# A change to a kernel

A Trainium2 kernel in raw Bass. Each change is traced through the code before it is run; then its result is given, and at the end why.

## The inputs

From the reference program:

~~~python
kernel_name = 'mk_prb_d1_jaxref_r8_0222c1'
~~~

The reference program's inputs, by name, type and shape:

~~~text
L0_attn_q_input: float32 [4, 512, 256]
L0_attn_Wq: float32 [256, 256]
L0_attn_bq: float32 [256]
L0_attn_Wk: float32 [16, 256]
L0_attn_bk: float32 [16]
L0_attn_Wv: float32 [16, 256]
L0_attn_bv: float32 [16]
L0_attn_Wo: float32 [256, 256]
L0_attn_bo: float32 [256]
L0_ffn_w_router: float32 [256, 32]
L0_ffn_corr_bias: float32 [32]
L0_ffn_gate_w: float32 [32, 256, 176]
L0_ffn_up_w: float32 [32, 256, 176]
L0_ffn_down_w: float32 [32, 176, 256]
L0_ffn_sh_gate_w: float32 [256, 352]
L0_ffn_sh_up_w: float32 [256, 352]
L0_ffn_sh_down_w: float32 [352, 256]
~~~

## The kernel

This version passes the check below. Parts that the changes do not touch are left out, as marked.

~~~python
from contextlib import ExitStack
import numpy as np
import concourse.bass as bass
from concourse import mybir
F32 = mybir.dt.float32
BF16 = mybir.dt.bfloat16
F16 = mybir.dt.float16
U32 = mybir.dt.uint32
I32 = mybir.dt.int32
ALU = mybir.AluOpType
ACT = mybir.ActivationFunctionType
AX = mybir.AxisListType.X
P = 128
B, T, D = 4, 512, 256
NTOK = B * T
NT = NTOK // P
IT = T // P
KC = D // P
SUB = 2
SR = P // SUB
NH, HD = 16, 16
# ... lines 22 to 24 left out
TOPK = 6
# ... lines 26 to 28 left out
NPB = 3
ORES = (0, 1, 2, 3, 4, 0, 1, 2, 5, 6, 7, 8, 3, 4, 0, 1)
NOB = 9
WCOL = KC * 2 * M + 2 * D
GU = KC * 2 * M
NSLOT = ((NTOK * TOPK) // SR + E - 1 + SUB - 1) // SUB
FULL = NTOK + P
RS = 4
ROUNDS = NSLOT // RS
assert NSLOT % RS == 0
TOKEN = D + E
ROW = TOKEN + 4
# ... lines 41 to 44 left out
ST_GROUP = 4
NG = NH // ST_GROUP
NPX = 4
NXN = 8
NY = 6
# ... lines 50 to 52 left out
QP, KP = (0, 0, 1, 1, 0, 2), (0, 1, 0, 1, 2, 0)
X_CUTS = ((0, 2), (2, 4), (4, 8), (8, 12), (12, 16))
SH = ((0, P), (P, P), (2 * P, 2 * M - 2 * P))
FIRST_LATE = 18
SOON = 1
NPAD = 4
EARLY_ROUTING, EARLY_CLEARS = 10, 18
CLEARED = (NSLOT + NPAD - 1) // NPAD
COPIED = 4
ZEROED = NTOK // (NPAD * P)
INITS = COPIED + SUB * 2 + 2 * (SUB - 1) * ZEROED
NIX = 3
# ... lines 65 to 70 stand in the diff
class Once:
    def __init__(self, eng):
        self.eng, self.top = eng, {}
    def wait_ge(self, sem, value):
        if value > self.top.get(id(sem), 0):
            self.top[id(sem)] = value
            self.eng.wait_ge(sem, value)
class Chain:
    def __init__(self, sem):
        self.sem, self.n = sem, 0
    def mark(self, ins):
        ins.then_inc(self.sem, 1)
        self.n += 1
        return self.n
class Plan:
    def __init__(self):
        self.steps, self.tail, self.nth, self.kinds = [], [], {}, {}
        self.used, self.last_of = {}, [None] * 8
        self.count = [0] * 9
        self.before = {}
# ... lines 91 to 93 left out
    def bank(self, key, *banks, speaker=None):
        self.before[key] = [u for u in dict.fromkeys(self.last_of[k] for k in banks) if u]
        speaker = banks[0] if speaker is None else speaker
        self.count[speaker] += 1
        self.used[key] = (speaker, self.count[speaker])
        for k in banks:
            self.last_of[k] = self.used[key]
def merged(a, b):
    out, j = [], 0
    for i, f in enumerate(a):
        out.append(f)
        upto = len(b) * (i + 1) // len(a)
        out += b[j:upto]
        j = upto
    return out
# ... lines 109 to 113 left out
def max_steps(b):
    if b == 0:
        return [("maxu", b, i, h0, nh, 2) for i, nh in enumerate((4, 2, 1, 1)) for h0 in range(0, NH, nh * 2)]
    return [("maxu", b, i, h0, nh, 1) for g in range(NG) for i, nh in enumerate((4, 2, 1, 1))
            for h0 in range(g * ST_GROUP, (g + 1) * ST_GROUP, nh)]
# ... lines 119 to 129 left out
def load_steps(e0, e1):
    return [("load", e) for e in range(e0, e1)]
def attend_steps(units, streams):
    out, late, due = [], None, []
    for b, groups in units:
# ... lines 135 to 142 left out
        for g in groups:
            for j in range(IT):
# ... lines 145 to 151 left out
                if late is not None:
                    out.append(("PV", *late))
                    if late[2] == IT - 1:
                        due = [[("heads", *late[:2])], []]
                        if late[1] == NG - 1:
# ... lines 157 to 159 left out
            if b + 2 < B:
                out.append(("stack", b + 2, g))
        assert done == [len(s) for _, _, s in fill], (b, done)
    return out + [("PV", *late)] + [s for d in due for s in d] + [("heads", *late[:2])]
def slots_of(j):
    return range(RS * j, RS * (j + 1))
def round_of(j):
# ... lines 167 to 170 left out
    if j == ROUNDS - 1:
        return [("gate_up", a), ("down", j - 1), ("gate_up", b)] + gated + [("down", j)]
    return [("gate_up", a), ("gate_up", b), ("down", j - 1), ("turn", a + 2), ("turn", b + 2)] + gated
def make_plan():
# ... lines 175 to 183 left out
    clears = [("clear", n) for n in range(CLEARED)]
# ... lines 185 to 188 left out
    early = proj_steps((2, KC), (3, KC)) + [("values", 2), ("values", 3), ("sigmoid",)]
    later = gate_steps(1)[7:] + proj_steps((2, 0), (2, 1)) + gate_steps(2) + proj_steps((3, 0), (3, 1))
    others = early + merged(later, routing[:EARLY_ROUTING])
    steps += merged(merged(max_steps(0), others), clears[:EARLY_CLEARS])
    last = gate_steps(3)
    steps += [("clamp", 0)] + last[:2] + [last[3], ("mrows", 0), last[2], ("max_out", 0)] + last[4:] + [("warm",)]
    sends = send_steps(0, NT)
    cuts = [len(sends) * n // 48 for n in (4, 26, 46)]
# ... lines 197 to 210 stand in the diff
    ends = [("load", 24), ("down", B - 1, 0), ("attT", b, 0), ("down", B - 1, 1), ("attT", b, 1),
            *load_steps(25, 27)]
    steps += merged(ends, sends[cuts[2]:]) + attend_steps([(B - 1, range(SOON))], streams)
    steps += [*load_steps(28, 30), ("sa", 0), ("sa", 1), *[("sb", i) for i in range(RS)]]
    tail = attend_steps([(3, range(SOON, NG))], {B - 1: []}) + [("attT", B - 1, 0), ("attT", B - 1, 1)]
    plan = Plan()
    scores = maxes = singles = firsts = 0
    def place(kind, *a):
# ... lines 219 to 223 left out
        elif kind in ("proj1", "values", "gate", "up"):
# ... lines 225 to 231 left out
        elif kind == "sb":
            plan.bank((kind, *a), (2, 3, 0, 1)[a[0]])
        elif kind in ("maxu", "down", "attT", "totals", "ranks", "experts"):
            plan.bank((kind, *a), S_BANKS[singles % 2])
            singles += 1
        elif kind in ("mrows", "heads"):
# ... lines 238 to 246 left out
    for j in range(ROUNDS):
        for what, p in round_of(j):
# ... lines 249 to 252 left out
            elif what == "gate_up":
                for s in range(2):
                    plan.bank(("sb", 2 * p + s), 2 - 2 * (p % 2) + s)
# ... lines 256 to 264 left out
def build(nc, x, first, proj, tables, shared, sdn, wts, out):
    plan = make_plan()
    nth, used, before = plan.nth, plan.used, plan.before
    with ExitStack() as ctx:
        def sb(name, shape, dt=F32):
            return ctx.enter_context(nc.sbuf_tensor(name, shape, dt))
        def sbv(name, shape, dt=F32):
            return sb(name, shape, dt)[tuple(slice(None) for _ in shape)]
        def sem(name):
            return ctx.enter_context(nc.semaphore(name))
        def sems(name, n):
            return [sem(f"{name}{i}") for i in range(n)]
        weights = sb("weights", [P, E * WCOL])
# ... lines 278 to 299 left out
        xnT = sb("xnT", [P, KC, NTOK])
        attT = sb("attT", [P, KC, NTOK])
        first_sb = sb("first_sb", [P, P + 8 + SUB + 1 + E])
        id_sb, col_sb, sub_sb, part_sb, iota_sb = parted(first_sb, ((P,), (8,), (SUB,), (1,), (E,)))
        ecol = sbv("ecol", [P, SUB])
        shared_sb = sb("shared_sb", [P, D + KC * D + KC * 4 * M])
# ... lines 306 to 309 left out
        sdn_sb = sb("sdn_sb", [P, len(SH), D])
# ... lines 311 to 313 left out
        mx = sbv("mx", [P, 2, NH, IT])
# ... lines 315 to 318 left out
        eid = slot_rows[:, SUB * P:SUB * P + NSLOT]
        mpart = sbv("mpart", [P, 2, 3, P], BF16)
        lrec = sbv("lrec", [P, 2, IT, ST_GROUP])
# ... lines 322 to 360 left out
        assert top[0] >= FIRST_LATE * WCOL
        dies = []
        def until(start, *key):
            dies.append((start, top[0], key))
# ... lines 365 to 368 left out
        until(start, "down", 1, IT - 1)
        start = top[0]
        qs = [carve([NH, T], BF16)]
        for g in range(NG):
            dies.append((start + g * ST_GROUP * T // 2, start + (g + 1) * ST_GROUP * T // 2, ("S", 2, g, IT - 1, 0)))
        start = top[0]
        ks = [first_k, carve([T], BF16), carve([T], BF16)]
        xn = carve([NXN, D])
        until(start, "attT", 2, 1)
        start = top[0]
        hidden += [carve([len(SH), T]), last_hidden]
# ... lines 380 to 386 stand in the diff
        k_late = weights[:, K_KEPT * WCOL:K_KEPT * WCOL + T // 2].bitcast(BF16)
        top[0] = LATER * WCOL
        pexp_last = [carve([2, T]) for _ in range(NPX)]
        o_rows = [xn[:, 0:4, :].rearrange("p (a b) d -> p a (b d)", a=2), carve([2, T]),
                  attT[:, 0, 0:2 * T].rearrange("p (a b) -> p a b", a=2)]
        att = [xn[:, 4:8, :]] * (B - 1) + [last_hidden[:, 0:2, :].rearrange("p a (b d) -> p (a b) d", d=D)]
        sgu_flat = sgu_sb.rearrange("p a b -> p (a b)")
        ores = [sgu_flat[:, i * D:(i + 1) * D] for i in range(5)] + [attT[:, 1, i * D:(i + 1) * D] for i in range(4)]
# ... lines 395 to 401 left out
        xg = [stage, slot_view(RS * ROW).rearrange("p (a b) -> p a b", a=RS)]
        xgT = [slot_view(2 * D).rearrange("p (s a b) -> p s a b", s=2, a=KC) for _ in range(2)]
        sg = [slot_view(M) for _ in range(2)]
        hh = [slot_view(3 * P) for _ in range(RS // 2)]
        hT = [v.rearrange("p (a b) -> p a b", a=3) for v in (slot_view(3 * P), v_sb.rearrange("p a b -> p (a b)")[:, 0:3 * P])]
        index = mx.rearrange("p a b c -> p (a b c)")[:, 0:NIX * RS].bitcast(U32).rearrange("p (a b) -> p a b", a=NIX)
        weight = slot_view(NIX * RS * (E + 1)).rearrange("p (a b c) -> p a b c", a=NIX, b=RS)
        assert slot_at[0] <= KC * NTOK
        rows_of_two = [(c, D * i) for c in range(KC) for i in range(IT)]
        ys = [attT[:, c, at:at + D] for c, at in rows_of_two[:NY]]
        second_gu = [attT[:, :, 2 * T:2 * T + 2 * M], sgu_flat[:, 0:GU].rearrange("p (a b) -> p a b", a=KC)]
        first_rest = [v[i * SR:i * SR + MR, 0:D] for v in (bo_sb, first_k.bitcast(F32)) for i in range(2)]
        second_dn = [sgu_flat[:, GU:GU + D], sgu_flat[:, GU + D:GU + 2 * D], attT[:, 1, 2 * D:3 * D], attT[:, 1, 3 * D:4 * D]]
        second_rest = [last_hidden[i * SR:i * SR + MR, 2, c * D:(c + 1) * D] for c in range(2) for i in range(2)]
        bank = ctx.enter_context(nc.psum_tensor("bank", [P, 8, 512], F32))
# ... lines 417 to 424 stand in the diff
        filled, emptied = sems("filled", 8), sems("emptied", 9)
        x_in = sems("x_in", len(X_CUTS))
        first_in, proj_in, tables_in, shared_in, sdn_in = [
            sem(n) for n in ("first_in", "proj_in", "tables_in", "shared_in", "sdn_in")]
        row_out, qk_out, max_in = sems("row_out", 4), sems("qk_out", NPB), sems("max_in", 2)
        stacked = [sems(f"stacked{b}_", NG) for b in range(B)]
        comb_out, init_in, cleared = sem("comb_out"), sem("init_in"), sem("cleared")
        loaded, stored, gathered, added = sem("loaded"), sems("stored", NOB), sems("gathered", 2), sems("added", NY)
        part_in = sems("part_in", 2 * PIECES)
# ... lines 434 to 441 stand in the diff
        high_done, mid_done = sem("high_done"), sem("mid_done")
        rest_done = {"dve": sem("rest_dve"), "pool": sem("rest_pool")}
        low_done = {"dve": sem("low_dve"), "pool": sem("low_pool")}
        clamp_done, mpart_done, pv_done = sem("clamp_done"), sem("mpart_done"), sem("pv_done")
        pairs_ready, gtop_done, masked_ready, mtop_done, selb_ready, comb_ready = [
            sem(n) for n in ("pairs_ready", "gtop_done", "masked_ready", "mtop_done", "selb_ready", "comb_ready")]
        ntile_done, below_ready, below_done, ends_ready, offs_ready = [
            sem(n) for n in ("ntile_done", "below_ready", "below_done", "ends_ready", "offs_ready")]
        slot_experts_done, spread_ready, places_ready, places_done, tokens_ready = [
            sem(n) for n in ("slot_experts_done", "spread_ready", "places_ready", "places_done", "tokens_ready")]
        pad_ready, sigmoid_done, silu_done = [sem(n) for n in ("pad_ready", "sigmoid_done", "silu_done")]
# ... lines 453 to 464 left out
        def is_late(b, g):
            return b == B - 1 and g >= SOON
        def pexp_of(b, g, u):
            return (pexp_last if is_late(b, g) else pexp_later if b else pexp_first)[u % NPX]
        def query_of(b, h):
            return q_late[:, h // 2, h % 2 * T:(h % 2 + 1) * T] if is_late(b, h // ST_GROUP) else qs[b % 2][:, h, :]
        def keys_of(b, g):
            return k_late if is_late(b, g) else ks[b % 3]
        def sums_of(b, g):
            return o_rows[1 if is_late(b, g) else 2 * (b == B - 1)][:, g % 2, :]
        def acc_of(i):
            return i % 2 if i < NSLOT - LAST else 0
        def slot_before(i):
            return next((j for j in range(i - 1, -1, -1) if acc_of(j) == acc_of(i)), None)
        def rows_of(j):
            return xg_d[RS * j * P:RS * (j + 1) * P, :].rearrange("(s p) c -> p s c", p=P)
# ... lines 481 to 487 left out
        def piece(h):
            return slice(h * NT * D // PIECES, (h + 1) * NT * D // PIECES)
# ... lines 490 to 495 left out
        def load_parts(eng, w):
            downs_done(w, ROUNDS - 1)
            for a in (1, 0):
                last = max(i for i in range(NSLOT) if acc_of(i) == a)
                w.wait_ge(added[last % NY], 16 * (last // NY + 1))
                for h in range(0, PIECES, a + 1):
                    for q in range(SUB):
                        eng.dma_start(part_of(a, q)[:, h * D * 2:(h + a + 1) * D * 2],
                                      tokens_of(acc_d[a][q * FULL:(q + 1) * FULL], h, a + 1)).then_inc(part_in[a * PIECES + h], 16)
        def sync_program(eng):
# ... lines 506 to 513 left out
            def split_out(b, c):
# ... lines 515 to 518 left out
                dst = q_d[b, :, c * P:(c + 1) * P, :] if c < KC else k_d[b]
                eng.dma_start(dst.rearrange("a p t -> p a t"), parts_sb[r:r + n, i]).then_inc(qk_out[i], 16)
            def stack(b, g):
                heads = slice(0, NH)
# ... lines 523 to 525 left out
                if b >= 2:
                    heads = slice(g * ST_GROUP, (g + 1) * ST_GROUP)
                    k, n = used["S", b - 2, g, IT - 1, 0]
                    w.wait_ge(filled[k], n)
                if g == 0:
                    for r in range(6):
                        eng.dma_start(ks[b % 3][16 * r:16 * r + 16, :], k_d[b, KP[r]]).then_inc(stacked[b][0], 16)
                for r in range(6):
                    eng.dma_start(qs[b % 2][16 * r:16 * r + 16, heads, :],
                                  q_d[b, QP[r]].rearrange("(d h) t -> d h t", h=NH)[:, heads, :]).then_inc(stacked[b][g], 16)
# ... lines 536 to 546 left out
            def load(n):
                if n == 0:
                    for i in range(NPB):
                        w.wait_ge(qk_out[i], 16 * len(proj_units) // NPB)
                    k, m = used["up", B - 1, len(SH) - 1]
                    w.wait_ge(emptied[k], m)
                    w.wait_ge(pv_done, nth["PV", 0, NG - 1, IT - 1])
                    w.wait_ge(slot_experts_done, 1)
                    w.wait_ge(places_done, 1)
                    w.wait_ge(comb_out, 16)
                    w.wait_ge(init_in, 16 * INITS)
# ... lines 558 to 568 stand in the diff
                k, n = used["down", b, i]
                t, u = b * IT + i, nth["down", b, i] - 1
                w.wait_ge(emptied[k], n)
                eng.dma_start(acc_d[0][t * P:(t + 1) * P, :], ores[ORES[u]]).then_inc(stored[ORES[u]], 16)
            def load_rows(j):
                if j == 1:
                    for n in range(NST):
                        w.wait_ge(sent[n], 16 * TOPK * NT // NST)
                    w.wait_ge(pv_done, nth["PV", B - 1, SOON - 1, IT - 1])
                else:
                    for p in (2 * j - 4, 2 * j - 3):
# ... lines 580 to 586 stand in the diff
                elif kind == "proj3":
                    split_out(*a)
                elif kind == "stack":
                    stack(*a)
                elif kind == "clear":
                    clear(*a)
                elif kind == "copy":
                    r = slice(a[0] * NTOK // COPIED, (a[0] + 1) * NTOK // COPIED)
                    eng.dma_start(acc_d[1][r, :], x[r, :]).then_inc(init_in, 16)
# ... lines 596 to 599 left out
                elif kind == "zero":
                    at = FULL + a[0] // 2 * NPAD * P
                    eng.dma_start(acc_d[a[0] % 2][at:at + NPAD * P, :].rearrange("(p i) c -> p i c", i=NPAD),
                                  pad_sb[:, :, 0:D]).then_inc(init_in, 16)
                elif kind == "combine":
                    w.wait_ge(tokens_ready, 1)
                    w.wait_ge(comb_ready, 1)
                    eng.dma_start(rows_d[:, D:ROW].rearrange("(t p) e -> p t e", p=P), comb).then_inc(comb_out, 16)
                elif kind == "fetch":
                    fetch(*a)
                elif kind == "load":
# ... lines 611 to 628 stand in the diff
                eng.dma_start(tokens_of(out, h), part_of(0, 0)[:, piece(h)]).then_inc(out_done, 16)
            w.wait_ge(out_done, 16 * PIECES)
        def scalar_program(eng):
            w, own = Once(eng), Chain(act_step)
            def load_const(dst, src, done):
                eng.dma_start(dst, src).then_inc(done, 16)
            load_const(first_sb[:, :], first, first_in)
            load_const(proj_sb, proj, proj_in)
            def turned_tokens(g):
                for t in (2 * g, 2 * g + 1):
                    k, n = used["norm", t]
                    w.wait_ge(filled[k], n)
                    eng.copy(xnT[:, :, t * P:(t + 1) * P],
# ... lines 642 to 647 left out
            def split_high(b, c):
# ... lines 649 to 661 left out
                else:
# ... lines 663 to 666 left out
                    eng.copy(vr_sb[0:HD + E, b % 2, :], bank[0:HD + E, k, :]).then_inc(emptied[k], 1)
                w.wait_ge(emptied[k], n)
                w.wait_ge(qk_out[i], 16 * (u // NPB))
                eng.copy(parts_sb[r:r + m, i, 0, :], q3).then_inc(high_done, 1)
            def split_mid(b, c):
# ... lines 672 to 674 left out
                eng.copy(parts_sb[r:r + m, i, 1, :], q32[r:r + m, i, :]).then_inc(mid_done, 1)
            def logits(b):
# ... lines 677 to 680 left out
                eng.copy(scores[:, b * IT:(b + 1) * IT, :], vr[:, :, HD:HD + E]).then_inc(emptied[k], 1)
            def sigmoids():
                k, n = used["values", B - 1]
# ... lines 684 to 697 left out
            def head_rows(b, g):
                at = b * NG + g
                if at >= 2:
                    k2, n2 = used["heads", (at - 2) // NG, (at - 2) % NG]
                    w.wait_ge(filled[k2], n2)
                w.wait_ge(pv_done, nth["PV", b, g, IT - 1])
                eng.copy(sums_of(b, g), bank[:, O_BANK, :]).then_inc(emptied[HEADS_SUM], 1)
            def turned_heads(b, half):
                k, n = used["attT", b, half]
                w.wait_ge(filled[k], n)
                eng.copy(attT[:, :, b * T + half * 2 * P:b * T + (half + 1) * 2 * P].rearrange("p c (i t) -> p i c t", t=P),
                         bank[:, k, :].rearrange("p (i c t) -> p i c t", i=2, c=KC)).then_inc(emptied[k], 1)
            def max_rows(b):
                w.wait_ge(mpart_done, b + 1)
# ... lines 712 to 717 stand in the diff
                m = SH[c][1]
                if u >= 2:
                    k3, n3 = used["up", (u - 2) // len(SH), (u - 2) % len(SH)]
                    w.wait_ge(emptied[k3], n3)
                w.wait_ge(filled[k], n)
                eng.activation(sh_act[0:m, u % 2, :], bank[0:m, k, :], ACT.Silu).then_inc(emptied[k], 1)
            def pair_turned(p):
                k, n = used["sa", p]
                if p >= 2:
                    k2, n2 = used["sb", 2 * (p - 2) + 1]
                    w.wait_ge(filled[k2], n2)
                w.wait_ge(filled[k], n)
                eng.copy(xgT[p % 2], bank[:, k, :].rearrange("p (s a b) -> p s a b", s=2, a=KC)).then_inc(emptied[k], 1)
            def slot_silu(i):
                k, n = used["sb", i]
                if i >= 2:
                    k2, n2 = used["sb", i - 2]
# ... lines 735 to 737 left out
            def pair_turned_hidden(p):
# ... lines 739 to 742 left out
                eng.copy(hT[p % 2], bank[:, k, 0:3 * P].rearrange("p (a b) -> p a b", a=3)).then_inc(emptied[k], 1)
            def slot_scaled(i):
                if i == 0:
                    all_stored(w)
                j, at = i // RS, i % RS // 2 * D
                k, n = used["sd", j, i % 2]
                w.wait_ge(added[i % NY], 16 * (i // NY))
                w.wait_ge(weight_done, j + 1)
                w.wait_ge(filled[k], n)
                eng.activation(ys[i % NY], bank[:, k, at:at + D], ACT.Copy,
                               scale=weight[:, j % NIX, i % RS, E:]).then_inc(emptied[k] if at else scaled_done, 1)
            def first_rows(i):
                if i == 0:
# ... lines 756 to 762 stand in the diff
                first = eng.value_load(erow[0:1, 0, i:i + 1]) & (E - 1)
                rows = slice(i % 2 * SR, i % 2 * SR + MR)
                eng.copy(first_rest[i % RS], weights[rows, bass.ds(first * WCOL + GU + D, D)]).then_inc(first_done, 1)
            def warm():
                eng.activation(lrec[:, 0, 0, 0:1], col_sb[:, 0:1], ACT.Exp, scale=-1.0)
            def take(kind, *a):
                if kind == "norm":
                    turned_tokens(*a)
# ... lines 771 to 781 left out
                elif kind == "masks":
                    w.wait_ge(tables_in, 16)
                    eng.copy(mask_sb, masks32).then_inc(mask_ready, 1)
                elif kind == "values":
                    logits(*a)
                elif kind == "sigmoid":
                    sigmoids()
                elif kind == "warm":
                    warm()
# ... lines 791 to 797 stand in the diff
                    head_rows(*a[:2])
                elif kind == "attT":
                    turned_heads(*a)
                elif kind == "gate":
                    gate(*a)
                elif kind == "max_out":
                    max_rows(*a)
                elif kind == "sa":
                    pair_turned(*a)
                elif kind == "sb":
# ... lines 808 to 848 left out
        def vector_program(eng):
            w, own = Once(eng), Chain(dve_step)
            for i in range(3):
                eng.memset(ks[i][96:128, :], 1.0).then_inc(dve_ready, 1)
# ... lines 853 to 899 left out
            def maximum(b, i, h0, nh, pair):
                k, n = used["maxu", b, i, h0, nh, pair]
                if b >= 2:
                    k2, n2 = used["mrows", b - 2]
# ... lines 904 to 909 left out
            def clamp(b):
                k, n = used[max_steps(b)[-1]]
                w.wait_ge(emptied[k], n)
                eng.tensor_scalar(mx[:, b % 2], mx[:, b % 2], -BIG / 10, -1.0, ALU.max, ALU.mult).then_inc(clamp_done, 1)
            def max_parts(b):
                k, n = used["mrows", b]
                i, rows = b % 2, NH * IT
                w.wait_ge(filled[k], n)
                eng.tensor_copy(mrow[0:rows, 0, :], bank[0:rows, k, 0:P]).then_inc(emptied[k], 1)
                if b >= 2:
                    w.wait_ge(max_in[i], 48)
                w.wait_ge(emptied[k], n)
                own.mark(eng.tensor_copy(mpart[0:rows, i, 0, :], mrow[0:rows, 0, :]))
                w.wait_ge(dve_step, own.n)
                own.mark(eng.tensor_tensor(mrow[0:rows, 1, :], mrow[0:rows, 0, :], mpart[0:rows, i, 0, :], ALU.subtract))
                w.wait_ge(dve_step, own.n)
                own.mark(eng.tensor_copy(mpart[0:rows, i, 1, :], mrow[0:rows, 1, :]))
                w.wait_ge(dve_step, own.n)
                eng.tensor_tensor(mpart[0:rows, i, 2, :], mrow[0:rows, 1, :], mpart[0:rows, i, 1, :],
                                  ALU.subtract).then_inc(mpart_done, 1)
            def heads(b, g):
                k, n = used["heads", b, g]
                s = g % 2
                o4 = bank[:, k, :].rearrange("p (i h c) -> p i h c", i=IT, h=ST_GROUP)
                w.wait_ge(filled[k], n)
                own.mark(eng.tensor_scalar(lrec[:, s], o4[:, :, :, HD], 1.0 / BIG, None, ALU.max))
                w.wait_ge(dve_step, own.n)
                own.mark(eng.reciprocal(lrec[:, s], lrec[:, s]))
                if b == B - 1:
                    k2, n2 = used["down", b, IT - 1]
                    w.wait_ge(filled[k2], n2)
                elif b:
                    k2, n2 = used["attT", b - 1, 1]
                    w.wait_ge(filled[k2], n2)
                w.wait_ge(dve_step, own.n)
                eng.tensor_tensor(att[b][:, :, g * 64:g * 64 + 64].rearrange("p i (h c) -> p i h c", h=ST_GROUP),
                                  o4[:, :, :, 0:HD], lrec[:, s].unsqueeze(3).to_broadcast([P, IT, ST_GROUP, HD]),
                                  ALU.mult).then_inc(emptied[k], 1)
# ... lines 948 to 984 left out
            def expert_numbers():
# ... lines 986 to 988 left out
                eng.tensor_copy(eid, bank[:, k, SUB * P:SUB * P + NSLOT]).then_inc(emptied[k], 1)
# ... lines 990 to 1006 left out
            def with_bias(b, i):
                k, n = used["down", b, i]
                u = nth["down", b, i] - 1
                w.wait_ge(stored[ORES[u]], 16 * ORES[:u].count(ORES[u]))
                if ORES[u] >= 5:
                    k2, n2 = used["down", 1, IT - 1]
# ... lines 1013 to 1015 left out
                eng.tensor_tensor(ores[ORES[u]], bank[:, k, 0:D], bo_sb, ALU.add).then_inc(emptied[k], 1)
            def slot_gated(i):
                k, n = used["sb", i]
                if i >= RS:
                    k2, n2 = used["sc", (i - RS) // 2]
                    w.wait_ge(filled[k2], n2)
                w.wait_ge(silu_done, i + 1)
                tile, s = hh[i // 2 % 2], i % 2
                eng.tensor_tensor(tile[:, s * P:(s + 1) * P], sg[s][:, 0:P], bank[:, k, M:M + P], ALU.mult)
# ... lines 1025 to 1031 stand in the diff
                own.mark(eng.tensor_tensor(weight[:, j % NIX, :, 0:E], iota_sb.unsqueeze(1).to_broadcast([P, RS, E]),
                                           eid[:, RS * j:RS * (j + 1)].unsqueeze(2).to_broadcast([P, RS, E]), ALU.is_equal))
                w.wait_ge(dve_step, own.n)
                own.mark(eng.tensor_tensor(weight[:, j % NIX, :, 0:E], weight[:, j % NIX, :, 0:E],
                                           xg[j % 2][:, :, D:TOKEN], ALU.mult))
                w.wait_ge(dve_step, own.n)
                eng.tensor_reduce(weight[:, j % NIX, :, E], weight[:, j % NIX, :, 0:E], AX, ALU.add).then_inc(weight_done, 1)
            second = {}
            def second_gate_up(i):
                if i == 0:
                    k2, n2 = used["experts",]
                    w.wait_ge(emptied[k2], n2)
                    k2, n2 = used["down", B - 2, IT - 1]
# ... lines 1045 to 1048 left out
                if i >= NCP:
                    k, n = used["sb", i - NCP]
# ... lines 1051 to 1053 left out
            def second_down(i):
                if i >= RS:
                    downs_done(w, i // RS - 1)
                eng.tensor_copy(second_dn[i % RS], weights[:, bass.ds(second[i] * WCOL + GU, D)]).then_inc(second_dn_done, 1)
            def second_down_rest(i):
                if i == 0:
                    k, n = used["down", B - 1, IT - 1]
                    w.wait_ge(filled[k], n)
                if i >= RS:
                    downs_done(w, i // RS - 1)
                rows = slice(i % 2 * SR, i % 2 * SR + MR)
                eng.tensor_copy(second_rest[i % RS], weights[rows, bass.ds(second[i] * WCOL + GU + D, D)]
                                ).then_inc(second_rest_done, 1)
            for kind, *a in plan.steps:
# ... lines 1068 to 1079 left out
                elif kind == "clamp":
                    clamp(*a)
                elif kind == "mrows":
                    max_parts(*a)
                elif kind == "heads":
                    heads(*a)
# ... lines 1086 to 1114 left out
                elif kind == "down":
# ... lines 1116 to 1118 left out
                elif kind == "sb":
                    second_gate_up(a[0] + 2)
                    slot_gated(*a)
            for j in range(ROUNDS):
                early = j == ROUNDS - 1
                for i in slots_of(j)[0:2] if early else slots_of(j) if j else ():
                    if i + 2 < NSLOT:
# ... lines 1126 to 1134 left out
            def merge(h):
                w.wait_ge(part_in[h], 16 * SUB)
                own.mark(eng.tensor_tensor(part_of(0, 0)[:, piece(h)], part_of(0, 0)[:, piece(h)], part_of(0, 1)[:, piece(h)], ALU.add))
                w.wait_ge(halves_done, h + 1)
                w.wait_ge(dve_step, own.n)
                ins = eng.tensor_tensor(part_of(0, 0)[:, piece(h)], part_of(0, 0)[:, piece(h)], part_of(1, 0)[:, piece(h)],
                                        ALU.add)
                if TAIL_ORDER[h // 2] == B - 1:
                    return own.mark(ins)
                ins.then_inc(merged_done, 1)
            def attended(h, summed):
                k, n = used["tail", h % 2]
# ... lines 1147 to 1158 stand in the diff
                attended(h, summed[h % 2])
        def gpsimd_program(eng):
            w, own = Once(eng), Chain(pool_step)
            eng.memset(half_neg, -0.5).then_inc(pool_ready, 1)
            for v, value in ((v_sb, 1.0), (sfc, HUGE), (masked, HUGE), (gsum, HUGE), (comb_flat, 0.0)):
                eng.memset(v, value).then_inc(pool_ready, 1)
            def deviations(g):
                ts = slice(2 * g, 2 * g + 2)
# ... lines 1167 to 1253 left out
            def add(i):
                a, y = acc_of(i), i % NY
# ... lines 1256 to 1260 left out
                if j is not None:
                    w.wait_ge(added[j % NY], 16 * (j // NY + 1))
                if i % RS < 2:
                    w.wait_ge(scaled_done, i // RS * 2 + i % RS + 1)
                else:
                    k, n = used["sd", i // RS, i % 2]
                    w.wait_ge(emptied[k], n)
                eng.indirect_dma_start(
                    out=acc_d[a][:, :], out_offset=bass.IndirectOffsetOnAxis(ap=index[:, i // RS % NIX, i % RS:i % RS + 1], axis=0),
                    in_=ys[y], in_offset=None, compute_op=ALU.add).then_inc(added[y], 16)
            for i in range(NSLOT):
                add(i)
            for h in range(PIECES):
                w.wait_ge(part_in[PIECES + h // 2 * 2], 16 * SUB)
                eng.tensor_tensor(part_of(1, 0)[:, piece(h)], part_of(1, 0)[:, piece(h)], part_of(1, 1)[:, piece(h)],
                                  ALU.add).then_inc(halves_done, 1)
        def tensor_program(eng):
# ... lines 1278 to 1312 left out
            def scores_by_row(b, i, h0, nh, pair):
                key = ("maxu", b, i, h0, nh, pair)
                k, n = used[key]
                wide = (i + 1) * P
                w.wait_ge(stacked[b][0], 16 * 12)
                if b >= 2 and h0 >= ST_GROUP:
                    w.wait_ge(stacked[b][h0 // ST_GROUP], 16 * 6)
                w.wait_ge(mask_ready, 1)
                for k2, n2 in before[key]:
                    w.wait_ge(emptied[k2], n2)
                for p in range(pair):
                    for h in range(nh):
                        eng.matmul(bank[:, k + p, h * wide:(h + 1) * wide],
                                   qs[b % 2][0:96, h0 + p * nh + h, i * P:(i + 1) * P], ks[b % 3][0:96, 0:wide],
# ... lines 1327 to 1330 left out
            def turn_max(b):
                k, n = used["mrows", b]
                for k2, n2 in before["mrows", b]:
                    w.wait_ge(emptied[k2], n2)
                w.wait_ge(clamp_done, b + 1)
                eng.transpose(bank[0:NH * IT, k, 0:P], mx[:, b % 2].rearrange("p h i -> p (h i)"),
                              id_sb).then_inc(filled[k], 1)
            def scores_by_key(b, g, j, half):
                k, n = used["S", b, g, j, half]
                heads, per = heads_of(j, half)
                c0, wide = j * P, T - j * P
                if not is_late(b, g):
# ... lines 1343 to 1349 stand in the diff
                    for m in range(per):
                        h = g * ST_GROUP + heads[p * per + m]
                        eng.matmul(bank[:, k + p, m * wide:(m + 1) * wide], keys_of(b, g)[0:VRQ, c0:c0 + P],
                                   query_of(b, h)[0:VRQ, c0:T], start=True, stop=True, skip_group_check=True)
                        ins = eng.matmul(bank[:, k + p, m * wide:m * wide + P], mask_sb[:, 0, :], mask_sb[:, 2, :],
                                         start=False, stop=True, skip_group_check=True)
                ins.then_inc(filled[k], 1)
            def weigh_values(b, g, j):
# ... lines 1358 to 1362 left out
                for h in range(ST_GROUP):
                    half = h // 2 if wide > 256 else 0
                    heads, per = heads_of(j, half)
                    k2, n2 = used["S", b, g, j, half]
                    at = heads.index(h)
# ... lines 1368 to 1372 left out
            def turn_heads(b, g):
                k, n = used["heads", b, g]
                k2, n2 = used["O", b, g]
                for k3, n3 in before["heads", b, g]:
# ... lines 1377 to 1381 left out
            def turn_attention(b, half):
# ... lines 1383 to 1385 left out
                k2, n2 = used["heads", b, NG - 1]
# ... lines 1387 to 1428 left out
            def shared_rows(b, tokens, out_rows):
                for c, (_, m) in enumerate(SH):
                    k2, n2 = used["up", b, c]
                    w.wait_ge(emptied[k2], n2)
                    ins = eng.matmul(out_rows, hidden[b][0:m, c, tokens], sdn_sb[0:m, c, :],
                                     start=(c == 0), stop=(b == B - 1 and c == len(SH) - 1), skip_group_check=True)
# ... lines 1435 to 1442 left out
            def down(b, i):
                k, n = used["down", b, i]
                for k2, n2 in before["down", b, i]:
# ... lines 1446 to 1449 left out
                if b < B - 1:
                    ins = attended_rows(b, tokens, bank[:, k, 0:D], False)
                ins.then_inc(filled[k], 1)
            def last_down(n):
                k, m = used["tail", n]
                for k2, n2 in before["tail", n]:
                    w.wait_ge(emptied[k2], n2)
                for i in range(2):
                    tokens = slice(2 * n + i, T, IT)
                    ins = attended_rows(B - 1, tokens, bank[:, k, i * D:(i + 1) * D], i == 0)
                ins.then_inc(filled[k], 1)
            def pair_turn(p):
                k, n = used["sa", p]
# ... lines 1463 to 1469 stand in the diff
                                            xg[j % 2][:, 2 * p % RS + m, c * P:(c + 1) * P], id_sb)
                ins.then_inc(filled[k], 1)
            expert = {}
            def slot_gate_up(i):
                k, n = used["sb", i]
                if i == 0:
                    k2, n2 = used["experts",]
                    w.wait_ge(emptied[k2], n2)
                    w.wait_ge(loaded, 16 * E)
                expert[i] = eng.value_load(erow[0:1, 0, i:i + 1]) & (E - 1)
                for k2, n2 in before["sb", i]:
# ... lines 1481 to 1492 left out
            def pair_turn_hidden(p):
# ... lines 1494 to 1496 left out
                for i in (2 * p, 2 * p + 1):
                    k2, n2 = used["sb", i]
# ... lines 1499 to 1502 left out
            def round_down(j):
# ... lines 1504 to 1509 left out
                for i in slots_of(j):
                    (k, _), turned, at = used["sd", j, i % 2], hT[i // 2 % 2], i % RS // 2 * D
# ... lines 1512 to 1514 left out
                    eng.matmul(bank[SR:P, k, at:at + D], turned[:, i % 2, SR:P], second_dn[i % RS],
                               start=(at == 0), stop=False, skip_group_check=True)
                w.wait_ge(first_done, RS * (j + 1))
                w.wait_ge(second_rest_done, RS * (j + 1))
                for i in slots_of(j):
                    (k, _), turned, at = used["sd", j, i % 2], hT[i // 2 % 2], i % RS // 2 * D
                    rest = slice(i % 2 * SR, i % 2 * SR + MR)
                    eng.matmul(bank[0:SR, k, at:at + D], turned[rest, 2, 0:SR], first_rest[i % RS],
                               start=False, stop=True, skip_group_check=True)
                    ins = eng.matmul(bank[SR:P, k, at:at + D], turned[rest, 2, SR:P], second_rest[i % RS],
# ... lines 1525 to 1527 left out
            def take(kind, *a):
# ... lines 1529 to 1536 left out
                elif kind == "mrows":
# ... lines 1538 to 1542 left out
                elif kind == "heads":
# ... lines 1544 to 1554 left out
                elif kind == "down":
                    down(*a)
                elif kind == "sa":
                    pair_turn(*a)
                elif kind == "sb":
# ... lines 1560 to 1562 left out
            for j in range(ROUNDS):
                for what, p in round_of(j):
# ... lines 1565 to 1567 left out
                    elif what == "down":
# ... lines 1569 to 1587 left out
def constants():
# ... lines 1589 to 1601 left out
    part = p // SR * FULL
    iota = np.broadcast_to(np.arange(E), (P, E))
    col = side_by_side(col, subs, part, iota).astype(np.float32)
    return dict(ident=ident, masks=masks, jc=jc, ltri=ltri, col=col)
def kernel(**inputs):
# ... lines 1607 to 1618 left out
    arrays = dict(
        x=a["q_input"].reshape(NTOK, D),
        first=side_by_side(c["ident"], c["col"]),
        proj=side_by_side(chunked(a["Wq"].reshape(NH, HD, D).transpose(1, 0, 2).reshape(D, D).T, KC),
                          chunked(np.concatenate([a["Wv"].T, a["w_router"],
                                                  np.zeros((D, K0 - HD - E), np.float32), a["Wk"].T], 1), KC),
                          a["bq"].reshape(NH, HD).T.reshape(KC, P).T,
# ... lines 1626 to 1632 left out
    args = [nc.dram_tensor(k, v.shape, mybir.dt.from_np(v.dtype), kind="ExternalInput").ap()
            for k, v in arrays.items()]
    y = nc.dram_tensor("out_y", (NTOK, D), F32, kind="ExternalOutput").ap()
    build(nc, *args, y)
    r = run_bass_kernel_spmd(nc, [arrays], core_ids=[0])
    return r.results[0]["out_y"].reshape(B, T, D)
~~~

## The check

Each version is built for the chip and then run in the instruction-level simulator with its race detector on. The run must end, and the outputs must be finite and agree with the reference within bounds. A version can fail by a data race, a semaphore race, a deadlock, NaN or inf, wrong values, a read of memory that it has not written, or a refusal by the build. The simulator fills memory that was never written with NaN and refuses most reads of bytes that still belong to an earlier tile. The race detector takes semaphore waits and drains, with what follows from them, as order. Queue order serves between TensorE's matmuls and transposes, except in the row-tile case below; on another engine it does not order a compute instruction's write after an earlier compute instruction's read, whatever the distance. It also counts as data races, when nothing orders them, two engines on one PSUM bank and 32-partition quadrant, reads included; two matmuls from different row tiles of one tiling mode into one bank and quadrant; and two Pool instructions in which different Q7 cores both read or both write the same 16 partitions, the cores being counted from each operand's start partition. A wait on an engine's compute instruction covers its earlier compute instructions. Most reads of SBUF or PSUM bytes last written under another tensor's name are refused, padding included.

## Change 1, to the kernel above

~~~diff
--- before.py
+++ after.py
@@ -65,6 +65,7 @@
 NCP = 2
 PIECES = 8
 KEPT, K_KEPT, LATER = 16, 15, 24
+EVEN = SOON * ST_GROUP // 2
 VRQ = 99
 TAIL_ORDER = (0, 1, 2, 3)
 ROUND = float(1 << 23)
@@ -197,14 +198,14 @@
     b = B - 2
     streams = [
         [(0, 36, max_steps(1) + [("clamp", 1)]), (37, 38, [("mrows", 1)]), (39, 40, [("max_out", 1)]), (1, 40, routing[EARLY_ROUTING:]),
-         (2, 34, merged(merged(clears[EARLY_CLEARS:], [("copy", n) for n in range(COPIED)]),
-                        [("zero", n) for n in range(2 * ZEROED)])), (41, 48, sends[:cuts[0]])],
-        [(0, 36, max_steps(2) + [("clamp", 2)]), (37, 38, [("mrows", 2)]), (39, 40, [("max_out", 2)]), (14, 46, [("down", 0, i) for i in range(IT)]),
+         (1, 12, clears[EARLY_CLEARS:]), (12, 40, merged([("zero", n) for n in range(2 * ZEROED)], [("copy", n) for n in range(COPIED)])),
+         (41, 48, sends[:cuts[0]])],
+        [(0, 32, max_steps(2) + [("clamp", 2)]), (33, 34, [("mrows", 2)]), (35, 36, [("max_out", 2)]), (14, 46, [("down", 0, i) for i in range(IT)]),
          (0, 48, sends[cuts[0]:cuts[1]]), (8, 48, load_steps(0, FIRST_LATE))],
-        [(0, 36, max_steps(3) + [("clamp", 3)]), (37, 38, [("mrows", 3)]), (38, 39, [("max_out", 3)]), (14, 28, [("down", 1, i) for i in range(IT)]),
-         (0, 48, sends[cuts[1]:cuts[2]]), (30, 31, load_steps(FIRST_LATE, 23)), (40, 41, [("load", 23)]), (45, 46, [("save",)]),
+        [(0, 32, max_steps(3) + [("clamp", 3)]), (33, 34, [("mrows", 3)]), (35, 36, [("max_out", 3)]), (14, 28, [("down", 1, i) for i in range(IT)]),
+         (0, 48, sends[cuts[1]:cuts[2]]), (37, 46, [*load_steps(FIRST_LATE, 23), *load_steps(30, 32), ("load", 23)]),
          (40, 41, [("spread",)]), (44, 45, [("experts",)])],
-        [(0, 2, [("down", B - 1, 2), ("down", B - 1, 3)]), (2, 3, load_steps(30, 32)),
+        [(0, 2, [("down", B - 1, 2), ("down", B - 1, 3)]),
          (5, 11, [*[("down", b, i) for i in range(IT)], ("load", 27)]), (7, 8, [("first_rows",)])],
     ]
     steps += attend_steps([(0, range(NG)), (1, range(NG)), (2, range(NG))], streams)
@@ -380,7 +381,7 @@
         until(start, "down", 2, IT - 1)
         start = top[0]
         qs.append(carve([NH, T], BF16))
-        until(start + SOON * ST_GROUP * T // 2, "saved")
+        until(start + SOON * ST_GROUP * T // 2, *max_steps(B - 1)[-1])
         dies.append((start, start + SOON * ST_GROUP * T // 2, ("S", B - 1, SOON - 1, IT - 1, 0)))
         assert top[0] == E * WCOL
         q_late = weights[:, KEPT * WCOL:(KEPT + NH // 2) * WCOL].bitcast(BF16).rearrange("p (e c) -> p e c", c=2 * WCOL)[:, :, 0:2 * T]
@@ -417,8 +418,7 @@
         rows_d = nc.dram_tensor("rows_d", [NTOK, ROW], F32).ap()
         q_d = nc.dram_tensor("q_d", [B, 3, D, T], BF16).ap()
         k_d = nc.dram_tensor("k_d", [B, 3, HD, T], BF16).ap()
-        save_q = nc.dram_tensor("save_q", [VRQ, NH * T], BF16).ap()
-        save_k = nc.dram_tensor("save_k", [VRQ, T], BF16).ap()
+        m_d = nc.dram_tensor("m_d", [3, NH * T], BF16).ap()
         xg_d = nc.dram_tensor("xg_d", [CLEARED * NPAD * P, ROW], F32).ap()
         acc_d = [nc.dram_tensor(f"acc_d{i}", [SUB * FULL, D], F32).ap() for i in range(2)]
         x_v = x.rearrange("(t p) d -> p t d", p=P)
@@ -434,8 +434,8 @@
         fetched, sent = sems("fetched", NST), sems("sent", NST)
         second_gu_done, second_dn_done, second_rest_done, first_done, weight_done, scaled_done = [
             sem(n) for n in ("second_gu_done", "second_dn_done", "second_rest_done", "first_done", "weight_done", "scaled_done")]
-        merged_done, out_done, halves_done, saved, restored = [
-            sem(n) for n in ("merged_done", "out_done", "halves_done", "saved", "restored")]
+        merged_done, out_done, halves_done, max_kept, restored, ones_done = [
+            sem(n) for n in ("merged_done", "out_done", "halves_done", "max_kept", "restored", "ones_done")]
         dve_step, act_step, pool_step = sem("dve_step"), sem("act_step"), sem("pool_step")
         pool_ready, dve_ready, mask_ready, bias_ready = sem("pool_ready"), sem("dve_ready"), sem("mask_ready"), sem("bias_ready")
         stats_done, rstd_done, norm_done, values_done = sem("stats_done"), sem("rstd_done"), sem("norm_done"), sem("values_done")
@@ -558,11 +558,8 @@
                     w.wait_ge(cleared, 16 * CLEARED)
                 for start, end, key in dies:
                     if start < (n + 1) * WCOL and end > n * WCOL:
-                        if key == ("saved",):
-                            w.wait_ge(saved, 32)
-                        else:
-                            k, m = used[key]
-                            w.wait_ge(filled[k], m)
+                        k, m = used[key]
+                        w.wait_ge(filled[k], m)
                 cols = slice(n * WCOL, (n + 1) * WCOL)
                 eng.dma_start(weights[:, cols], wts[:, cols]).then_inc(loaded, 16)
             def store(b, i):
@@ -580,7 +577,11 @@
                         k, n = used["sa", p]
                         w.wait_ge(filled[k], n)
                     w.wait_ge(weight_done, j - 1)
-                eng.dma_start(xg[j % 2], rows_of(j)).then_inc(gathered[j % 2], 16)
+                eng.dma_start(xg[j % 2][:, 0:2, :], rows_of(j)[:, 0:2, :]).then_inc(gathered[j % 2], 16)
+                if j >= RS:
+                    i = RS * (j - 3) - 1
+                    w.wait_ge(added[i % NY], 16 * (i // NY + 1))
+                eng.dma_start(xg[j % 2][:, 2:4, :], rows_of(j)[:, 2:4, :]).then_inc(gathered[j % 2], 16)
             for kind, *a in plan.steps:
                 if kind == "rows":
                     rows(*a)
@@ -611,18 +612,18 @@
                     load(*a)
                 elif kind == "down":
                     store(*a)
-                elif kind == "save":
-                    w.wait_ge(dve_ready, 3)
-                    w.wait_ge(max_in[1], 96)
-                    eng.dma_start(save_q, qs[1][0:VRQ].rearrange("p h t -> p (h t)")).then_inc(saved, 16)
-                    eng.dma_start(save_k, ks[0][0:VRQ]).then_inc(saved, 16)
             for j in range(1, ROUNDS):
                 load_rows(j)
             k, n = used["sb", NSLOT - 1]
             w.wait_ge(filled[k], n)
             w.wait_ge(second_gu_done, NSLOT)
-            eng.dma_start(k_late[0:VRQ], save_k).then_inc(restored, 16)
-            eng.dma_start(q_late[0:VRQ], save_q.rearrange("p (e c) -> p e c", e=NH // 2)).then_inc(restored, 16)
+            for r, n, part in ((0, 2, 0), (2, 2, 0), (4, 1, 2), (5, 1, 0)):
+                eng.dma_start(k_late[16 * r:16 * (r + n), :], k_d[B - 1, part:part + n].rearrange("a d t -> (a d) t")).then_inc(restored, 16)
+            for r in range(6):
+                eng.dma_start(q_late[16 * r:16 * r + 16, EVEN:, :],
+                              q_d[B - 1, QP[r]].rearrange("(d e h) t -> d e (h t)", e=NH // 2, h=2)[:, EVEN:, :]).then_inc(restored, 16)
+            w.wait_ge(max_kept, 16)
+            eng.dma_start(q_late[96:VRQ, EVEN:, :], m_d.rearrange("j (e c) -> j e c", e=NH // 2)[:, EVEN:, :]).then_inc(restored, 16)
             load_parts(eng, w)
             for h in range(PIECES):
                 w.wait_ge(merged_done, h + 1)
@@ -712,6 +713,8 @@
                 for j in range(3):
                     eng.dma_start(qs[b % 2][96 + j:97 + j, :, :].rearrange("p h (i t) -> p (h i) t", t=P),
                                   mpart[0:NH * IT, b % 2, j, :]).then_inc(max_in[b % 2], 16)
+                if b == B - 1:
+                    eng.dma_start(m_d.rearrange("j (r t) -> r j t", t=P), mpart[0:NH * IT, b % 2, :, :]).then_inc(max_kept, 16)
             def gate(b, c):
                 k, n = used["gate", b, c]
                 u = len(SH) * b + c
@@ -756,7 +759,6 @@
                     for key in (("experts",), ("down", B - 2, IT - 1), ("down", B - 1, IT - 1)):
                         k, n = used[key]
                         w.wait_ge(emptied[k], n)
-                    w.wait_ge(saved, 32)
                     w.wait_ge(loaded, 16 * E)
                 if i >= RS:
                     downs_done(w, i // RS - 1)
@@ -791,7 +793,8 @@
                 elif kind == "first_rows":
                     for n in range(NST):
                         w.wait_ge(sent[n], 16 * TOPK * NT // NST)
-                    eng.dma_start(xg[0], rows_of(0)).then_inc(gathered[0], 16)
+                    eng.dma_start(xg[0][:, 0:2, :], rows_of(0)[:, 0:2, :]).then_inc(gathered[0], 16)
+                    eng.dma_start(xg[0][:, 2:4, :], rows_of(0)[:, 2:4, :]).then_inc(gathered[0], 16)
                 elif kind == "S":
                     exps(*a)
                 elif kind == "PV" and a[2] == IT - 1:
@@ -1025,7 +1028,7 @@
                 eng.tensor_tensor(tile[:, 2 * P + s * SR:2 * P + s * SR + MR], sg[s][:, P:M], bank[:, k, M + P:2 * M],
                                   ALU.mult).then_inc(emptied[k], 1)
             def round_weights(j):
-                w.wait_ge(gathered[j % 2], 16 * (j // 2 + 1))
+                w.wait_ge(gathered[j % 2], 32 * (j // 2 + 1))
                 for i in range(RS * (j - NIX), RS * (j - NIX + 1)) if j >= NIX else ():
                     w.wait_ge(added[i % NY], 16 * (i // NY + 1))
                 eng.tensor_scalar(index[:, j % NIX, :], xg[j % 2][:, :, TOKEN].bitcast(U32), part_sb, None, ALU.add)
@@ -1147,12 +1150,14 @@
                 w.wait_ge(filled[k], n)
                 w.wait_ge(dve_step, summed)
                 eng.tensor_tensor(part_of(0, 0)[:, piece(h)], part_of(0, 0)[:, piece(h)], bank[:, k, :], ALU.add).then_inc(merged_done, 1)
-            for g in range(SOON, NG):
+            k, n = used["sb", NSLOT - 1]
+            w.wait_ge(filled[k], n)
+            eng.memset(k_late[96:128, :], 1.0).then_inc(ones_done, 1)
+            for g in range(SOON, NG - 1):
                 heads(B - 1, g)
-                if g < NG - 1:
-                    merge(2 * (g - SOON))
-                    merge(2 * (g - SOON) + 1)
-            for h in range(2 * (NG - 1 - SOON), PIECES - 2):
+            for h in range(PIECES - 2):
+                if h == 2:
+                    heads(B - 1, NG - 1)
                 merge(h)
             summed = [merge(h) for h in (PIECES - 2, PIECES - 1)]
             for h in (PIECES - 2, PIECES - 1):
@@ -1343,7 +1348,8 @@
                     w.wait_ge(dve_ready, 3)
                     w.wait_ge(max_in[b % 2], 48 * (b // 2 + 1))
                 else:
-                    w.wait_ge(restored, 32)
+                    w.wait_ge(restored, 16 * 11)
+                    w.wait_ge(ones_done, 1)
                 for k2, n2 in before["S", b, g, j, half]:
                     w.wait_ge(emptied[k2], n2)
                 for p in range(2):
@@ -1463,7 +1469,7 @@
                 for k2, n2 in before["sa", p]:
                     w.wait_ge(emptied[k2], n2)
                 j = p // 2
-                w.wait_ge(gathered[j % 2], 16 * (j // 2 + 1))
+                w.wait_ge(gathered[j % 2], 32 * (j // 2 + 1))
                 for m in range(2):
                     for c in range(KC):
                         ins = eng.transpose(bank[:, k, (KC * m + c) * P:(KC * m + c + 1) * P],
~~~

### Trace

1. Hunks in order.
   - `EVEN = 2`.
   - Streams retimed: clears, zeros and copies move; `max_steps(2)` and `max_steps(3)` end at 32; `mrows` 33, `max_out` 35; `save` goes; loads 30 and 31 move from the b=3 unit into b=2's stream, window (37, 46).
   - The lifetime of `qs[1]` past its first four heads ends at `*max_steps(B - 1)[-1]` instead of `"saved"`.
   - `save_q`, `save_k` become `m_d`; `saved` becomes `max_kept`, `ones_done`.
   - `load` loses its `saved` branch.
   - `load_rows` and `first_rows` send two DMAs, with an `added` wait before the second one in `load_rows`; the `gathered` waits become 32s.
   - Restores of `k_late` and `q_late` come from `k_d`, `q_d`, `m_d`.
   - `max_rows(3)` also writes `m_d`.
   - DVE gains a memset of `k_late[96:128]` and reorders heads and merges.
   - PE waits `16 * 11` and `ones_done`.

2. `gathered` counts. Round 0: two DMAs, 32, on `gathered[0]`; wait `32 * (0 // 2 + 1)` = 32. Round 2: 64 = `32 * 2`. Round 27: `gathered[1]`, 14 odd rounds, 14*32 = 448 = `32 * (27 // 2 + 1)`. Can round j+2 mix its increments with round j's? `load_rows(j)` first waits `filled` of `sa` for pairs 2j-4 and 2j-3, and `pair_turn` had waited for the full earlier count. No mixing.

3. The new `added` wait. NSLOT = (192 + 31 + 1)//2 = 112 with E = 32, so ROUNDS = 28. For j = 4, i = 3: `added[3]` >= 16. For j = 27, i = 95: 95 % 6 = 5, value 16*16 = 256. It asks for round j-4's last add while round j is loaded; those rows were loaded long before, so no cycle appears. `slot_scaled` waits `added[i % NY]` at `16 * (i // NY)` before reuse, so each value has one meaning.

4. Restored data. K: (0,2,0) puts parts 0,1 on rows 0 to 31; (2,2,0) repeats them on rows 32 to 63; then part 2 and part 0. That is `KP = (0, 1, 0, 1, 2, 0)`. Q: `(d e h) t` with e = 8, h = 2, d = 16 gives head 2e+h, as `query_of` reads it. `EVEN:` leaves heads 4 to 15, just those of g >= 1. The maximum rows: `m_d` index j, r*128+t with r = h*4+i matches the qs layout `(h i) t`. DMA count 4 + 6 + 1 = 11, so 176 matches `16 * 11`. `max_kept` orders the read of `m_d` after its write.

5. Does the restore hit live weights? `k_late` takes 256 fp32 columns and each `q_late` expert takes 512; GU = 4M, and M > 128 by `SH`, so only gate/up columns are touched. The sync program waits for `filled` of the last `sb` and `second_gu_done` NSLOT. The DVE memset waits only for `filled` of `("sb", NSLOT - 1)`. Its own earlier copies read gate/up columns, and queue order does not protect a DVE write after a DVE read. The PE's last gate/up uses the last second-expert copy, so it must have waited for it; the lines of that wait are left out. Partitions 96 to 127 and the DMA rows 0 to 95 do not overlap.

6. DVE tail. `heads(3,1)`, `heads(3,2)`, merges 0 and 1, `heads(3,3)`, merges 2 to 5. `lrec[:, 1]` is written again in `heads(3,3)` after `heads(3,1)` read it; `heads(3,2)` waits on `dve_step` marks issued after that read, which covers it. `merge` relies on `part_in` and `halves_done`, neither of which needs `heads(3,3)` in the printed lines.

7. Loads 30 and 31. `qs[1]` is the last carve: `[NH, T]` BF16 = 4096 fp32 columns, ending at `E * WCOL`. Heads 4 to 15 fill its last 3072. WCOL = 4M + 512 > 1024 and at most 1280 for M up to 192, so expert 31 lies wholly in those columns, and expert 30 as well (two experts take at most 2560 columns). Both meet only the `until(start + SOON * ST_GROUP * T // 2, *max_steps(B - 1)[-1])` entry. The load therefore waits for `filled` of `("maxu", 3, 3, 15, 1, 1)`: the last `maxu` matmul for b = 3.

8. Who else touches these bytes? After that matmul come `clamp(3)`, `mrows(3)`, `max_parts(3)`, then `max_rows(3)` on the ACT queue: `eng.dma_start(qs[b % 2][96 + j:97 + j, :, :]..., mpart[...]).then_inc(max_in[b % 2], 16)`. With b = 3 this writes `qs[1]` partitions 96, 97 and 98 for all sixteen heads, heads 4 to 15 included. The change keeps the full `:` over heads. The sync DMA `eng.dma_start(weights[:, cols], wts[:, cols])` writes all 128 partitions of the same columns.

9. Is there any order between the two DMAs? Formerly `save` waited `max_in[1]` 96 and the load waited `saved` 32; both waits are gone. The stream position (`max_out` at 35, loads from 37) orders only trace order on different queues. The Trainium skill's DMA page says DMAs are not ordered across engines, and that the completion semaphore is the ordering available. Candidate indirect waits: the sync queue's earlier load of expert 22 waits on S entries of b = 2 at most, whose PE instructions wait for `max_in[0]`, not `max_in[1]` 96. The PE waits `max_in[1]` at 96 only in `scores_by_key(3, ...)`, after b = 2's stream. DVE's `max_in[1]` wait is 48, for b = 1. `max_kept` is waited for only after the rounds. Loads 28 and 29 are protected by `("S", B - 1, SOON - 1, IT - 1, 0)`, but they come later.

10. Could left-out sync lines supply a wait on `max_in[1]`? The fetch and rows helpers are hidden, but the printed `load` and plan show none, and the removed `save` branch held the visible one. If the late write lands second, three partitions of experts 30 and 31 are also corrupted.

11. Weighing. Counts, restored layouts and the DVE tail close, apart from the hidden PE wait for the memset. The unordered pair of DMA writes into `qs[1]` rows 96 to 98, columns of experts 30 and 31, is independent of timing for a race detector and comes early in the run. The forecast is a data race, with wrong values only as its possible consequence.

Verdict before the run: it fails with a data race (chance of passing: 10 in 100).

### Result

The version failed with a data race.

~~~text
RaceCondition: Single-core race (core 0)
WRITE(weights) without proper synchronization with prior op WRITE(weights) that updates loaded to 384, but this WRITE only waited on loaded >= 288. Both are SDMA packets (numbered per (queue, engine) ring, over the whole run, in the order their producers registered them): prior is packets on HWDGE queue of SP (qSPDynamicHW) engines 0,1,2,3,4,5,6,7,8,9,10,11,12,13,14,15 (#199 on engine 0); current is packets on HWDGE queue of Activation (qActDynamicHW) engines 0,1,2,3,4,5,6,7,8,9,10,11,12,13,14,15 (#16 on engine 0): different DMA queues, and nothing but a waited semaphore orders packets across  [cut]
Prior Instruction I-325 :  SP DMACopy wait:S[filled5]>=83 out=[dt.float32@weights_set+36480:[[38912, 128], [1, 1216]]] in=[dt.float32@in_wts_set+36480:[[38912, 128], [1, 1216]]] queue=qSPDynamicHW mode=Copy oob_is_err=True cce_op=AluOpType.bypass single_packet=False ant_dge_precooked=True  update:S[loaded]+=16
Current Instruction I-966 : ACT DMACopy wait:S[mpart_done]>=4 out=[dt.bfloat16@weights_set+7540736:[[77824, 1], [128, 64], [1, 128]]] in=[dt.bfloat16@mpart_set+384:[[768, 64], [1, 1], [1, 128]]] queue=qActDynamicHW mode=Copy oob_is_err=True cce_op=AluOpType.bypass single_packet=False ant_dge_precooked=False  update:S[max_in1]+=16
~~~

## Trying a fix

Steps 8 and 9 found it. In the message, which is cut, 36480 is 30 * 1216: expert 30's load, the 24th, `loaded` 384. ACT's write is `max_rows(3)`, which waited for 288. Heads 4 to 15 now use `m_d`, so only heads 0 to 3 need that write.

~~~diff
--- before.py
+++ after.py
@@ -711,7 +711,8 @@
             def max_rows(b):
                 w.wait_ge(mpart_done, b + 1)
+                nh = SOON * ST_GROUP if b == B - 1 else NH
                 for j in range(3):
-                    eng.dma_start(qs[b % 2][96 + j:97 + j, :, :].rearrange("p h (i t) -> p (h i) t", t=P),
-                                  mpart[0:NH * IT, b % 2, j, :]).then_inc(max_in[b % 2], 16)
+                    eng.dma_start(qs[b % 2][96 + j:97 + j, 0:nh, :].rearrange("p h (i t) -> p (h i) t", t=P),
+                                  mpart[0:nh * IT, b % 2, j, :]).then_inc(max_in[b % 2], 16)
                 if b == B - 1:
                     eng.dma_start(m_d.rearrange("j (r t) -> r j t", t=P), mpart[0:NH * IT, b % 2, :, :]).then_inc(max_kept, 16)
~~~

For b = 3 the writes now end at column 35840, below expert 30's 36480. Experts 28 and 29 still wait for S of group 0, and the PE waits for `max_in[1]` at 96 before it. Each DMA still adds 16, and rows 0 to 15 of `mpart` are heads 0 to 3. The memset of `k_late` and the reordered tail lean on left-out waits, so a second, hidden fault is the main risk. Chance of passing: 82 in 100.

The patched version passed the check.

The run confirms that no reported race is left; the patched version was not run on a chip. The patch cures the fault: the `max_rows(3)` writes now stay clear of experts 30 and 31, with no wait added. It gives up no part of the change, since `m_d` still receives all sixteen heads. A wait for `max_in[1]` at 96 before loads 30 and 31 in `load` would also order the two sets of DMAs (not run).

## Why change 1 failed

What decides the case is that a semaphore wait, and not trace position, orders DMAs on different queues; the message says so, and the Trainium skill's DMA page names the completion semaphore as the ordering available. Before the change, `save` waited for `max_in[1]` at 96 and the load for `saved` at 32. On a chip the three `max_rows(3)` writes, if they landed after the loads, would overwrite rows 96 to 98 of the weights of experts 30 and 31 (not run).

The trace in hindsight. The forecast was right, for the right cause. Steps 7 to 9 decided it: the load tied to the last `maxu`, the all-heads write, and the two lost waits. WCOL = 1216 gives M = 176, inside step 7's bounds. Step 5 left the wait behind the memset to unseen lines; the patched version keeps that memset and passed, which settles it for the checker alone. Step 10 supposed that unseen sync lines hold no `max_in[1]` wait; the reported race bears out that no such order existed.

To carry over. When a change removes a save step and its semaphore and ties a buffer's reuse to an earlier event, list every other access to those bytes, including DMAs on another queue, and check that the reuse is ordered after each of them, by the new event or by another wait, or that the access no longer reaches the reused columns.
